# State-space image block: convolution, four-direction scan, and band-limited polynomial MLP

A Trainium2 kernel in raw Bass, and a series of changes to it. Each change is traced through the code, then its result is given.

The kernel runs three phases over eight 64×64 images with 96 channels: `pre_phase` normalises, projects and convolves, `scan_phase` runs a selective scan in four directions, and `post_phase` sums the directions, gates, projects and applies an MLP between an upsampling and a downsampling. Each phase records one `Queue` per engine; every op adds one to its queue's semaphore and returns a mark, a semaphore with a count, that later ops wait on. `DmaRing` deals DMAs over six semaphores on SP and lets each semaphore have one DMA in flight. In `post_phase`, `gather` sums 32 staged pieces per image into `y`, using two slots of `tmp` that later hold `sq` and `rs`, while `resample` moves the previous image through `t1`, `xu`, `hs` and `t2`. The two are generators stepped by a driver loop, and entries of `free` carry the marks that protect reused buffers.

## The inputs

The reference program's inputs, by name, type and shape:

~~~text
x: float32 [8, 64, 64, 96]
L0_conv_in_proj_w: float32 [384, 96]
L0_conv_conv_w: float32 [192, 1, 3, 3]
L0_conv_conv_b: float32 [192]
L0_conv_x_proj_w: float32 [4, 38, 192]
L0_conv_dt_proj_w: float32 [4, 192, 6]
L0_conv_dt_proj_b: float32 [4, 192]
L0_conv_A_logs: float32 [768, 16]
L0_conv_Ds: float32 [768]
L0_conv_ln_g: float32 [192]
L0_conv_ln_b: float32 [192]
L0_conv_out_proj_w: float32 [96, 192]
L1_conv_W1: float32 [384, 96]
L1_conv_b1: float32 [384]
L1_conv_W2: float32 [96, 384]
L1_conv_b2: float32 [96]
L1_conv_coef: float32 [384, 3]
~~~

## The kernel

This version passes the check below.

~~~python
from contextlib import ExitStack
import numpy as np
import concourse.bass as bass
from concourse import mybir
ALU = mybir.AluOpType
ACT = mybir.ActivationFunctionType
AX = mybir.AxisListType
F32 = mybir.dt.float32
F32R = mybir.dt.float32r
NB = 8
HW = 64
L = HW * HW
C = 96
ND = 192
NS = 16
NK = 4
NR = 6
HID = 384
PADW = HW + 2
TC = 1024
NCH = L // TC
NG = 4
NJ = 3
YLAG = 3
FILL = ["x_pe", "x_ac", "x_ve", "dt_pe", "dt_ac0", "dt_ac1", "dt_ac2", "dt_ve", "dt_mul",
        "rep00_pe", "rep00_ac", "rep01_pe", "rep01_ac", "bc00_pe", "bc00_ac", "bc01_pe", "bc01_ac",
        "bc10_pe", "bc10_ac", "bc11_pe", "bc11_ac", "bc20_pe", "bc20_ac", "bc21_pe", "bc21_ac",
        "rep10_pe", "rep10_ac", "rep11_pe", "rep11_ac"]
NEW_CHUNK = [(0, "x_pe"), (1, "x_ac x_ve"), (2, "dt_pe"), (3, "dt_ac0 dt_ac1 dt_ac2"),
             (4, "dt_ve dt_mul rep00_pe rep01_pe"), (6, "rep00_ac rep01_ac"), (7, "bc00_pe bc01_pe"),
             (8, "bc00_ac bc01_ac bc10_pe bc11_pe"), (9, "bc10_ac bc11_ac rep10_pe rep11_pe"),
             (10, "rep10_ac rep11_ac bc20_pe bc21_pe"), (11, "bc20_ac bc21_ac"), (12, "rep20_pe rep21_pe"),
             (13, "rep20_ac rep21_ac"), (16, "rep30_pe rep31_pe"), (17, "rep30_ac rep31_ac")]
SAME_CHUNK = [(1, "dt_pe"), (2, "dt_ac0 dt_ac1 dt_ac2"), (3, "dt_ve dt_mul"), (6, "bc00_pe bc01_pe"),
              (7, "bc00_ac bc01_ac"), (8, "bc10_pe bc11_pe"), (9, "bc10_ac bc11_ac"), (10, "bc20_pe bc21_pe"),
              (11, "bc20_ac bc21_ac")]
NEXT_IMAGE = [(7, "x_pe"), (8, "x_ac x_ve"), (9, "dt_pe"), (10, "dt_ac0 dt_ac1 dt_ac2"),
              (11, "dt_ve dt_mul bc00_pe bc01_pe bc00_ac bc01_ac rep00_pe rep01_pe rep00_ac rep01_ac"),
              (12, "bc10_pe bc11_pe bc10_ac bc11_ac"), (13, "bc20_pe bc21_pe bc20_ac bc21_ac"),
              (14, "rep10_pe rep11_pe rep10_ac rep11_ac"), (15, "rep20_pe rep21_pe"), (16, "rep20_ac rep21_ac"),
              (18, "rep30_pe rep31_pe"), (19, "rep30_ac rep31_ac")]
FIRST_CHUNK = [(4, "dt_pe"), (5, "dt_ac0 dt_ac1 dt_ac2 dt_ve dt_mul"), (8, "bc00_pe bc01_pe"),
               (9, "bc00_ac bc01_ac bc10_pe bc11_pe"), (10, "bc10_ac bc11_ac bc20_pe bc21_pe"), (11, "bc20_ac bc21_ac")]
CARRY_LAG = 2
UPLAG, BACKLAG = 1, 2
DLU_ON_VE = (0, 0, 0, 0)
class Queue:
    def __init__(self, sem):
        self.sem = sem
        self.n = 0
        self.items = []
        self.waited = {}
    def wait(self, *marks):
        for m in marks:
            if m is None:
                continue
            sem, count = m
            if self.waited.get(sem.num, 0) < count:
                self.waited[sem.num] = count
                self.items.append((0, sem, count))
    def op(self, fn, *marks):
        self.wait(*marks)
        self.n += 1
        self.items.append((1, fn, self.sem, 1))
        return (self.sem, self.n)
    def emit(self, eng):
        for it in self.items:
            if it[0] == 0:
                eng.wait_ge(it[1], it[2])
            elif it[0] == 2:
                eng.preload_act_table_set("natural_log_exp_and_others")
            else:
                it[1](eng).then_inc(it[2], it[3])
class DmaRing:
    def __init__(self, queue, sems):
        self.queue = queue
        self.sems = sems
        self.counts = [0] * len(sems)
        self.i = 0
    def dma(self, out, in_, *marks):
        k = self.i % len(self.sems)
        self.i += 1
        if self.counts[k]:
            self.queue.wait((self.sems[k], self.counts[k]))
        self.queue.wait(*marks)
        self.counts[k] += 16
        self.queue.items.append((1, lambda e: e.dma_start(out, in_), self.sems[k], 16))
        return (self.sems[k], self.counts[k])
    def drain(self):
        for s, c in zip(self.sems, self.counts):
            if c:
                self.queue.wait((s, c))
class Phase:
    def __init__(self, nc, ctx, name):
        def sem(x):
            return ctx.enter_context(nc.semaphore(f"{name}_{x}"))
        self.nc = nc
        self.pe, self.ve, self.ac, self.po, self.sp = (Queue(sem(x)) for x in ("pe", "ve", "ac", "po", "sp"))
        self.ld = DmaRing(self.sp, [sem(f"ld{i}") for i in range(6)])
        self.st = DmaRing(self.sp, [sem(f"st{i}") for i in range(6)])
    def run(self):
        self.ld.drain()
        self.st.drain()
        with self.nc.Block() as block:
            @block.sync
            def _(e):
                self.sp.emit(e)
            @block.tensor
            def _(e):
                self.pe.emit(e)
            @block.vector
            def _(e):
                self.ve.emit(e)
            @block.scalar
            def _(e):
                self.ac.emit(e)
            @block.gpsimd
            def _(e):
                self.po.emit(e)
def pre_phase(nc, P, T, S):
    win, cwr, cww, cb, gmat, eps = (T(n, s) for n, s in (
        ("win", [C, 2 * ND]), ("cwr", [C, 9, C]), ("cww", [C, 9]), ("cb", [C, 2]), ("gmat", [C, C]), ("eps", [C, 1])))
    wtap = [T(f"wtap{i}", [C, 9, C], F32R) for i in range(2)]
    wins = [T(f"wins{i}", [C, 2 * ND], F32R) for i in range(2)]
    m_w = [P.ld.dma(win[:], S["winT"]), P.ld.dma(cwr[:], S["cwr"]), P.ld.dma(cb[:], S["cb"]),
           P.ld.dma(cww[:], S["cww"]), P.ld.dma(gmat[:], S["gmat"])]
    m_eps = P.ve.op(lambda e: e.memset(eps[:], 1e-5))
    m = P.ve.op(lambda e: e.tensor_copy(wins[0][:], win[:]), *m_w)
    m = P.ve.op(lambda e: e.tensor_tensor(wins[1][:], win[:], wins[0][:], ALU.subtract), m)
    for t in range(9):
        m = P.ve.op(lambda e, t=t: e.tensor_tensor(cwr[:, t, :], win[:, 0:C], cwr[:, t, :], ALU.mult), *m_w)
    m = P.ve.op(lambda e: e.tensor_copy(wtap[0][:], cwr[:]), m)
    m_tap = P.ve.op(lambda e: e.tensor_tensor(wtap[1][:], cwr[:], wtap[0][:], ALU.subtract), m)
    xt = [T(f"xt{i}", [C, L]) for i in range(2)]
    xp = [[T(f"xp{i}{j}", [C, PADW, PADW], F32R) for j in range(2)] for i in range(2)]
    xc = [T(f"xc{i}", [C, PADW, PADW]) for i in range(2)]
    NX = 6
    xs = T("xs", [C, NX, 1024])
    st = T("st", [C, 8, 6])
    mv = T("mv", [C, 8])
    ps = S["psum"]
    m_pad = []
    for t in (xp[0][0], xp[0][1], xc[0], xp[1][0], xp[1][1], xc[1]):
        a = t[:].bitcast(F32) if t.dtype == F32R else t[:]
        m_pad += [P.po.op(lambda e, v=v: e.memset(v, 0.0)) for v in (a[:, 0, :], a[:, PADW - 1, :], a[:, 1:HW + 1, 0:1], a[:, 1:HW + 1, HW + 1:PADW])]
    ps_free = [None] * 8
    xs_free = [None] * NX
    free = {}
    count = [0, 0]
    late = []
    def bank():
        g = count[0] % 8
        count[0] += 1
        return g, ps_free[g]
    def slot():
        x = count[1] % NX
        count[1] += 1
        return x, xs_free[x]
    def store(x, name, b, half, q, m):
        xs_free[x] = P.st.dma(S[name][b, half, :, q * 1024:(q + 1) * 1024], xs[:, x, :], m)
    def load(b):
        s = b % 2
        free[("x", b)] = P.ld.dma(xt[s][:], S["xT"][b], free.get(("xt", s)))
    def stats(b):
        s = b % 2
        for i in range(8):
            m = P.ve.op(lambda e, i=i: e.bn_stats(st[:, i, :], xt[s][:, i * 512:(i + 1) * 512]), free[("x", b)])
        m = P.ve.op(lambda e: e.bn_aggr(mv[:, 0:2], st[:].rearrange("p a b -> p (a b)")), m, free.get("mv"))
        m = P.ve.op(lambda e: e.scalar_tensor_tensor(mv[:, 1:2], mv[:, 0:1], mv[:, 0:1], mv[:, 1:2], ALU.mult, ALU.add), m)
        g, fr = bank()
        m = P.pe.op(lambda e: e.matmul(ps[g][0:C, 0:2], gmat[:], mv[:, 0:2], start=True, stop=True), m, m_w[4], fr)
        m = ps_free[g] = P.ve.op(lambda e: e.tensor_copy(mv[:, 2:4], ps[g][0:C, 0:2]), m)
        m = P.ve.op(lambda e: e.scalar_tensor_tensor(mv[:, 4:5], mv[:, 2:3], mv[:, 2:3], mv[:, 3:4], ALU.mult, ALU.subtract), m)
        m = P.ac.op(lambda e: e.activation(mv[:, 5:6], mv[:, 4:5], ACT.Ln, bias=eps[:], scale=-1.0), m, m_eps)
        m = P.ac.op(lambda e: e.activation(mv[:, 6:7], mv[:, 5:6], ACT.Exp, scale=-0.5), m)
        free[("norm", b)] = P.ve.op(lambda e: e.scalar_tensor_tensor(mv[:, 7:8], mv[:, 2:3], -1.0, mv[:, 6:7], ALU.mult, ALU.mult), m)
    def normalise(b):
        s = b % 2
        v = xt[s][:].rearrange("p (h w) -> p h w", w=HW)
        m = free["mv"] = P.ac.op(lambda e: e.activation(xt[s][:], xt[s][:], ACT.Identity, bias=mv[:, 7:8], scale=mv[:, 6:7]),
                                 free[("norm", b)])
        hi, lo = (t[:, 1:HW + 1, 1:HW + 1] for t in xp[s])
        m = P.po.op(lambda e: e.tensor_copy(hi, v), m, free.get(("xp", s)), *m_pad)
        m = P.po.op(lambda e: e.tensor_tensor(lo, v, hi, ALU.subtract), m)
        free[("xt", s)] = free[("xn", b)] = m
    def product(o, w, x, first, last):
        def mm(e):
            for i, (p, q) in enumerate(((0, 0), (0, 1), (1, 0))):
                r = e.matmul(o, w[p], x[q], start=first and i == 0, stop=last and i == 2)
            return r
        return mm
    def project(b, col, h0, fn):
        s = b % 2
        g, fr = bank()
        m = P.pe.op(product(ps[g][0:C, :], [w[:, col:col + C] for w in wins],
                            [x[:, h0 + 1:h0 + 9, 1:HW + 1] for x in xp[s]], True, True), free[("xn", b)], m_tap, fr)
        ps_free[g] = m = fn(g, m)
        return m
    def inner(b):
        s = b % 2
        for r in range(8):
            to = xc[s][:, r * 8 + 1:r * 8 + 9, 1:HW + 1]
            free[("xc", b, r)] = project(b, C, r * 8, lambda g, m, to=to: P.ac.op(
                lambda e: e.copy(to, ps[g][0:C, :].rearrange("p (h w) -> p h w", w=HW)), m, free.get(("xc", s)), *m_pad))
    def conv_pe(b, q):
        s = b % 2
        x, fx = slot()
        for r in range(2):
            h0 = q * 16 + r * 8
            g, fr = bank()
            def mm(e, g=g, h0=h0):
                for t in range(9):
                    i = product(ps[g][0:C, :], [w[:, t, :] for w in wtap],
                                [v[:, h0 + t // 3:h0 + t // 3 + 8, t % 3:t % 3 + HW] for v in xp[s]], t == 0, t == 8)(e)
                return i
            m = P.pe.op(mm, free[("xn", b)], m_tap, fr)
            free[("xp", s)] = m
            m = ps_free[g] = P.ac.op(lambda e, g=g, r=r: e.activation(
                xs[:, x, r * 512:(r + 1) * 512], ps[g][0:C, :], ACT.Silu, bias=cb[:, 0:1]), m, fx, *m_w)
        store(x, "xa", b, 0, q, m)
    def gate(b, half, q):
        x, fx = slot()
        for r in range(2):
            m = project(b, ND + half * C, q * 16 + r * 8, lambda g, m, r=r: P.ac.op(
                lambda e: e.activation(xs[:, x, r * 512:(r + 1) * 512], ps[g][0:C, :], ACT.Silu), m, fx))
        free[("xp", b % 2)] = (P.pe.sem, P.pe.n)
        store(x, "sz", b, half, q, m)
    def conv_ve(b, q):
        s = b % 2
        x, fx = slot()
        acc = xs[:, x, :].rearrange("p (h w) -> p h w", w=HW)
        m = None
        for t in range(9):
            v = xc[s][:, q * 16 + t // 3:q * 16 + t // 3 + 16, t % 3:t % 3 + HW]
            if t == 0:
                m = P.ve.op(lambda e, v=v: e.tensor_scalar(acc, v, cww[:, 0:1], None, ALU.mult), fx,
                            free[("xc", b, min(7, 2 * q + 2))], *m_w)
            else:
                m = P.ve.op(lambda e, v=v, t=t: e.scalar_tensor_tensor(acc, v, cww[:, t:t + 1], acc, ALU.mult, ALU.add), m)
        free[("xc", s)] = m
        def silu():
            m2 = P.ac.op(lambda e: e.activation(xs[:, x, :], xs[:, x, :], ACT.Silu, bias=cb[:, 1:2]), m, *m_w)
            store(x, "xa", b, 1, q, m2)
        late.append(silu)
    load(0)
    if NB > 1:
        load(1)
    stats(0)
    normalise(0)
    for b in range(NB):
        inner(b)
        for q in range(4):
            conv_pe(b, q)
            if late:
                late.pop(0)()
            conv_ve(b, q)
            for half in range(2):
                gate(b, half, q)
            if q == 0 and b + 1 < NB:
                stats(b + 1)
            if q == 1 and b + 1 < NB:
                normalise(b + 1)
                if b + 2 < NB:
                    load(b + 2)
    late.pop(0)()
    P.run()
def scan_phase(nc, P, T, S):
    wx = T("wx", [C, NK, 2, C])
    dtw = T("dtw", [38, NK * ND])
    dtb = T("dtb", [C, NK * 2])
    ndtb = T("ndtb", [C, NK * 2])
    c20 = T("c20", [C, 1])
    am = T("am", [128, NK * 2 * NJ * NG])
    selb = T("selb", [C, 8, 128], F32R)
    seld = T("seld", [C, NJ, 128])
    sely = T("sely", [128, 32])
    rep = T("rep", [128, NG, 2, TC])
    selbf = rep[0:C, 0, 0, :].rearrange("p (a b) -> p a b", b=128)
    m_c = [P.ld.dma(wx[:], S["wx"]), P.ld.dma(dtw[32:38, :], S["dtw"]), P.ld.dma(dtb[:], S["dtb"]),
           P.ld.dma(am[:], S["alog"]), P.ld.dma(selbf, S["selb"]),
           P.ld.dma(seld[:], S["seld"]), P.ld.dma(sely[:], S["sely"])]
    P.ac.items.append((2,))
    m = P.ac.op(lambda e: e.activation(am[:], am[:], ACT.Exp), *m_c)
    m_am = P.ac.op(lambda e: e.mul(am[:], am[:], -1.0), m)
    m_sel = P.ve.op(lambda e: e.tensor_copy(selb[:], selbf), *m_c)
    m_c20 = P.ve.op(lambda e: e.memset(c20[:], 20.0))
    m_nb = P.ve.op(lambda e: e.tensor_scalar(ndtb[:], dtb[:], -1.0, 20.0, ALU.mult, ALU.add))
    u = T("u", [C, 2, L])
    yt = T("yt", [C, TC])
    NRING = 6
    dlr = T("dlr", [128, NRING, TC])
    dur = T("dur", [128, NRING, TC])
    NE, NH, NC_ = 4, 3, 6
    E = T("E", [128, NE, TC])
    H = T("H", [128, NH, TC])
    HC = T("HC", [128, NC_, TC])
    dl = T("dl", [C, TC])
    dlu = T("dlu", [C, TC])
    sx = T("sx", [C, TC], F32R)
    dts = T("dts", [38, TC])
    car = T("car", [128, 2 * NJ * NG])
    psum = S["psumall"]
    stage = [psum[:, 0:1024], psum[:, 1024:2048], psum[:, 2048:3072]]
    dbs = T("dbs", [128, 2, TC])
    dbu = [dbs[:, 0, :], dbs[:, 1, :]]
    yps = psum[:, 3072:4096]
    free = {}
    stage_idle = [0, 1, 2]
    def view(t, k, half, t0):
        if k % 2 == 0:
            return t[:, half, t0:t0 + TC]
        return t[:, half, :].rearrange("p (h w) -> p w h", w=HW)[:, t0 // HW:(t0 + TC) // HW, :]
    def viewn(t, k, half, t0, n):
        if k % 2 == 0:
            return t[:, half, t0:t0 + n]
        return t[:, half, :].rearrange("p (h w) -> p w h", w=HW)[:, t0 // HW:(t0 + n) // HW, :]
    def shaped(ap, k):
        return ap if k % 2 == 0 else ap.rearrange("p (w h) -> p w h", h=HW)
    def next_stage():
        i = stage_idle.pop(0)
        return i, free.get(("stage", i))
    def stage_done(i, m):
        stage_idle.append(i)
        free[("stage", i)] = m
    steps = [(b, k, ci, half) for b in range(NB) for k in range(NK) for ci in range(NCH) for half in range(2)]
    m_u = {}
    rep_ready = {}
    rep_used = {(0, 0): m_sel}
    slots = {}
    u_reads = []
    def t_of(k, ci):
        return TC * (ci if k < 2 else NCH - 1 - ci)
    def load_u(b):
        m_u[b] = [P.ld.dma(u[:, h, :], S["xa"][b, h], *u_reads) for h in range(2)]
    def prep(n):
        b, k, ci, half = steps[n]
        t0 = t_of(k, ci)
        st = {}
        kk = k * 2 + half
        def x_pe():
            i, fr = next_stage()
            def mm(e):
                for sub in range(2):
                    for h in range(2):
                        r = e.matmul(stage[i][0:C, sub * 512:(sub + 1) * 512], wx[:, k, h, :],
                                     viewn(u, k, h, t0 + sub * 512, 512), start=(h == 0), stop=(h == 1))
                return r
            st["x"] = i, P.pe.op(mm, fr, *m_u[b], *m_c)
            u_reads.append(st["x"][1])
        def x_ac():
            i, m = st["x"]
            st_x["dts"] = P.ac.op(lambda e: e.copy(dts[32:38, :], stage[i][32:38, :]), m, free.get("dts"))
            st["sx"] = P.ac.op(lambda e: e.copy(sx[:], stage[i][0:C, :]), m, free.get("sx"))
        def x_ve():
            i, _ = st["x"]
            m = P.ve.op(lambda e: e.tensor_tensor(sx[64:96, :], stage[i][64:96, :], sx[64:96, :], ALU.subtract),
                        st["sx"], st_x["dts"])
            st_x["sx"] = m
            stage_done(i, m)
        def rep_pe(g, c):
            i, fr = next_stage()
            def mm(e):
                for sub in range(2):
                    r = e.matmul(stage[i][:, sub * 512:(sub + 1) * 512], selb[:, 2 * g + c, :],
                                 sx[:, sub * 512:(sub + 1) * 512], start=True, stop=True)
                return r
            free["sx"] = m = P.pe.op(mm, fr, st_x["sx"], m_sel)
            st[("rep", g, c)] = i, m
        def rep_ac(g, c):
            i, m = st[("rep", g, c)]
            rep_ready[(g, c)] = P.ac.op(lambda e: e.copy(rep[:, g, c, :], stage[i][:]), m, rep_used.get((g, c)))
            stage_done(i, rep_ready[(g, c)])
        def dt_pe():
            i, fr = next_stage()
            def mm(e):
                for sub in range(2):
                    r = e.matmul(stage[i][0:C, sub * 512:(sub + 1) * 512],
                                 dtw[32:38, k * ND + half * C:k * ND + (half + 1) * C],
                                 dts[32:38, sub * 512:(sub + 1) * 512], start=True, stop=True)
                return r
            free["dts"] = m = P.pe.op(mm, fr, st_x["dts"], *m_c)
            st["dt"] = i, m
        def dt_ac0():
            i, m = st["dt"]
            st["relu"] = P.ac.op(lambda e: e.activation(dlu[:], stage[i][0:C, :], ACT.Relu, bias=ndtb[:, kk:kk + 1],
                                                        scale=-1.0), m, free.get("dlu"), m_nb)
        def dt_ac1():
            st["exp"] = P.ac.op(lambda e: e.activation(dlu[:], dlu[:], ACT.Exp, bias=c20[:], scale=-1.0),
                                st["relu"], m_c20)
        def dt_ac2():
            st["ln"] = P.ac.op(lambda e: e.activation(dlu[:], dlu[:], ACT.Ln, bias=1.0), st["exp"])
        def dt_ve():
            i, _ = st["dt"]
            m = P.ve.op(lambda e: e.scalar_tensor_tensor(dl[:], stage[i][0:C, :], dtb[:, kk:kk + 1], dlu[:],
                                                         ALU.add, ALU.max), st["ln"], free.get("dl"))
            st["dl"] = m
            stage_done(i, m)
        def dt_mul():
            q = P.ve if DLU_ON_VE[n % 4] else P.po
            st["dlu"] = q.op(lambda e: e.tensor_tensor(shaped(dlu[:], k), shaped(dl[:], k), view(u, k, half, t0),
                                                       ALU.mult), st["dl"], *m_u[b])
            u_reads.append(st["dlu"])
        def bc_pe(j, c):
            src, key = ((dl, "dl"), (dlu, "dlu"))[c]
            i, fr = next_stage()
            def mm(e):
                for sub in range(2):
                    x = e.matmul(stage[i][:, sub * 512:(sub + 1) * 512], seld[:, j, :],
                                 src[:, sub * 512:(sub + 1) * 512], start=True, stop=True)
                return x
            free[key] = m = P.pe.op(mm, fr, st[key])
            st[("bc", j, c)] = i, m
        def bc_ac(j, c):
            r = (NJ * n + j) % NRING
            dst, key = ((dlr, "dl"), (dur, "dlu"))[c]
            i, m = st[("bc", j, c)]
            slots[(n, j, key)] = ma = P.ac.op(lambda e: e.copy(dst[:, r, :], stage[i][:]), m, free.get((key, "ring", r)))
            stage_done(i, ma)
        fs = {"x_pe": x_pe, "x_ac": x_ac, "x_ve": x_ve, "dt_pe": dt_pe, "dt_ac0": dt_ac0, "dt_ac1": dt_ac1,
              "dt_ac2": dt_ac2, "dt_ve": dt_ve, "dt_mul": dt_mul}
        for c in range(2):
            for j in range(NJ):
                fs[f"bc{j}{c}_pe"] = lambda j=j, c=c: bc_pe(j, c)
                fs[f"bc{j}{c}_ac"] = lambda j=j, c=c: bc_ac(j, c)
            for g in range(NG):
                fs[f"rep{g}{c}_pe"] = lambda g=g, c=c: rep_pe(g, c)
                fs[f"rep{g}{c}_ac"] = lambda g=g, c=c: rep_ac(g, c)
        return fs
    st_x = {}
    def unit(n, g, j, un):
        b, k, ci, half = steps[n]
        r = (NJ * n + j) % NRING
        ae = ((k * 2 + half) * NJ + j) * NG + g
        e_ = un % NE
        m_e = P.ac.op(lambda e: e.activation(E[:, e_, :], dlr[:, r, :], ACT.Exp, scale=am[:, ae:ae + 1]),
                      slots[(n, j, "dl")], free.get(("E", e_)), m_am)
        if g == NG - 1:
            free[("dl", "ring", r)] = m_e
        d_ = un % 2
        m_d = P.ve.op(lambda e: e.tensor_tensor(dbu[d_], dur[:, r, :], rep[:, g, 0, :], ALU.mult),
                      slots[(n, j, "dlu")], rep_ready[(g, 0)], free.get(("dbu", d_)))
        if g == NG - 1:
            free[("dlu", "ring", r)] = m_d
        rep_used[(g, 0)] = m_d
        if pending:
            pending.pop()()
        pending.append(lambda: unit_tail(n, g, j, un, m_e, m_d))
    def unit_tail(n, g, j, un, m_e, m_d):
        b, k, ci, half = steps[n]
        cc = (half * NJ + j) * NG + g
        e_, h_, c_, d_ = un % NE, un % NH, un % NC_, un % 2
        init = 0.0 if ci == 0 else car[:, cc:cc + 1]
        if k < 2:
            def scan(e):
                return e.tensor_tensor_scan(H[:, h_, :], E[:, e_, :], dbu[d_], init, ALU.mult, ALU.add)
            last = TC - 1
        else:
            def scan(e):
                return e.tensor_tensor_scan(H[:, h_, ::-1], E[:, e_, ::-1], dbu[d_][:, ::-1], init, ALU.mult, ALU.add)
            last = 0
        m_h = P.ve.op(scan, m_d, m_e, free.get(("H", h_)), free.get(("Hcar", h_)), free.get(("car", cc)))
        free[("dbu", d_)] = m_h
        free[("E", e_)] = m_h
        m_p = P.po.op(lambda e: e.tensor_tensor(HC[:, c_, :], H[:, h_, :], rep[:, g, 1, :], ALU.mult),
                      m_h, rep_ready[(g, 1)], free.get(("HC", c_)))
        rep_used[(g, 1)] = m_p
        free[("H", h_)] = m_p
        def carry():
            free[("car", cc)] = free[("Hcar", h_)] = P.ac.op(
                lambda e: e.copy(car[:, cc:cc + 1], H[:, h_, last:last + 1]), m_h)
        if ci < NCH - 1:
            at(un + CARRY_LAG, carry)
        group.append((c_, j, m_p))
        if j == NJ - 1:
            items = list(group)
            group.clear()
            def mm(e):
                for sub in range(2):
                    for (c, jj, _) in items:
                        x = e.matmul(yps[32 * jj:32 * jj + 32, sub * 512:(sub + 1) * 512], sely[:],
                                     HC[:, c, sub * 512:(sub + 1) * 512], start=(g == 0), stop=(g == NG - 1))
                return x
            def ysum():
                m = P.pe.op(mm, m_p, free.get("yps") if g == 0 else None)
                for (c, _, _) in items:
                    free[("HC", c)] = m
                free["ydone"] = m
            at(un + YLAG, ysum)
    group = []
    pending = []
    events = {}
    def at(when, fn):
        events.setdefault(when, []).append(fn)
    def yout(n):
        b, k, ci, half = steps[n]
        t0 = t_of(k, ci)
        m = P.ac.op(lambda e: e.copy(yt[:], yps[0:C, :]), free["ydone"], free.get("yt"))
        free["yps"] = m
        free["yt"] = P.st.dma(S["yk"][b, k, half, :, t0:t0 + TC], yt[:], m)
    load_u(0)
    fs = prep(0)
    for name in FILL:
        fs[name]()
    for g in (2, 3):
        for c in range(2):
            at(6 * g - 12, fs[f"rep{g}{c}_pe"])
            at(6 * g - 11, fs[f"rep{g}{c}_ac"])
    un = 0
    for n, (b, k, ci, half) in enumerate(steps):
        at(un + 12 + YLAG, lambda n=n: yout(n))
        if n + 1 < len(steps):
            nb, _, _, nh = steps[n + 1]
            fs = prep(n + 1)
            if nb != b:
                u_done = list(u_reads)
                u_reads.clear()
                m_u[nb] = [P.ld.dma(u[:, h, :], S["xa"][nb, h], *u_done) for h in range(2)]
            plan = NEXT_IMAGE if nb != b else NEW_CHUNK if nh == 0 else FIRST_CHUNK if (k, ci) == (0, 0) else SAME_CHUNK
            for x, names in plan:
                for name in names.split():
                    at(un + x, fs[name])
        for x in range(12):
            unit(n, x // NJ, x % NJ, un)
            for f in events.pop(un, ()):
                f()
            un += 1
    pending.pop()()
    while events:
        for f in events.pop(min(events)):
            f()
    P.run()
def skewed(count, *stages):
    for t in range(count + len(stages) - 1):
        for s in reversed(range(len(stages))):
            if 0 <= t - s < count:
                stages[s](t - s)
        yield
def post_phase(nc, P, T, S):
    jm = T("jm", [C, C])
    lng = T("lng", [C, 2])
    lnb = T("lnb", [C, 2])
    eps = T("eps2", [C, 1])
    wo = T("wo", [C, 2, 128])
    w1t = T("w1t", [C, HID])
    b1 = T("b1", [128, 3])
    w2s = T("w2s", [128, 3, 128])
    co = T("co", [128, 3, 3])
    b2 = T("b2", [1, C])
    ut = T("ut", [128, 128])
    dn = T("dn", [128, 128])
    g2 = T("g2", [C, C])
    one = T("one", [128, 64])
    ds = T("ds", [C, 2, NK])
    dsum = T("dsum", [C, 2])
    y = T("y", [128, 2, L])
    x1 = T("x1", [128, HW, C])
    t1 = T("t1", [128, C * 128])
    t2 = T("t2", [128, 128, C])
    tmp = T("tmp", [C, 2, 1024])
    sz = T("szt", [C, 2, 2, 512])
    sq = tmp[:, 0, :].rearrange("p (a l) -> p a l", a=2)
    rs = tmp[:, 1, :].rearrange("p (a l) -> p a l", a=2)
    xu = [T(f"xu{i}", [C, 2, 512], F32R) for i in range(2)]
    hs = T("hs", [128, 2, 3, 512])
    s12 = T("s12", [128, 2, C])
    cm = T("cm", [C, 8])
    w1s = [T(f"w1s{i}", [C, 2, HID], F32R) for i in range(2)]
    w1f = T("w1f", [C, HID])
    b1p = T("b1p", [128, 2, 3])
    b1a = T("b1a", [128, 2, 3])
    cr = T("cr", [1, C])
    w2t = t2[:, 0:3, :]
    m_c = [P.ld.dma(a, S[n]) for a, n in ((jm[:], "jmat"), (lng[:], "lng"), (lnb[:], "lnb"), (wo[:], "woT"),
                                          (w1t[:], "w1T"), (b1[:], "b1"), (w2t, "w2T"),
                                          (co[:], "coef"), (b2[:], "b2"), (ut[0:64, :], "upT"), (ut[64:128, :], "upT"),
                                          (dn[:], "dnT"), (g2[:], "gmat2"), (ds[:], "ds"))]
    m_eps = P.ve.op(lambda e: e.memset(eps[:], 1e-5))
    m_one = P.ve.op(lambda e: e.memset(one[:], 1.0))
    m_ds = P.ve.op(lambda e: e.tensor_reduce(dsum[:], ds[:], AX.X, ALU.add), *m_c)
    m = P.ve.op(lambda e: e.memset(w2s[:], 0.0))
    m_w2s = P.ve.op(lambda e: e.tensor_copy(w2s[:, :, 0:C], w2t), m)
    ps = S["psum"]
    ps_free = [None] * 8
    turn = [0]
    free = {}
    done = {}
    def bank():
        g = turn[0] % 8
        turn[0] += 1
        return g, ps_free[g]
    def matmuls(g, fr, calls, *marks):
        def mm(e):
            for (o, l, r, first, last) in calls:
                x = e.matmul(o, l, r, start=first, stop=last)
            return x
        return P.pe.op(mm, fr, *marks)
    g, fr = bank()
    m = matmuls(g, fr, [(ps[g][0:1, 0:C], co[:, i, 0:1], w2t[:, i, :], i == 0, i == 2) for i in range(3)], *m_c)
    free["t2"] = m_r = ps_free[g] = P.ve.op(lambda e: e.tensor_tensor(cr[:], ps[0][0:1, 0:C], b2[:], ALU.add), m, m_w2s)
    def parts(o, w, x, first=True, last=True):
        return [(o, w[p], x[q], first and i == 0, last and i == 2) for i, (p, q) in enumerate(((0, 0), (0, 1), (1, 0)))]
    def gather(b):
        p = b % 2
        lo, hi = 64 * p, 64 * p + 64
        xb = x1[lo:hi, :, :]
        m_x1 = P.ld.dma(xb.rearrange("p w c -> p (w c)"), S["xh"][b], free.get(("x1", p)))
        m_y = []
        st = {}
        m_0 = [P.ld.dma(y[0:C, h, :], S["yk"][b, 0, h], free.get("y")) for h in range(2)]
        terms = [(h, k, part) for h in range(2) for k in (2, 0, 1, 3) for part in range(4)]
        def load(n):
            h, k, part = terms[n]
            src = S["yk"][b, k, h] if k else S["xa"][b, h]
            st[n] = P.ld.dma(tmp[:, n % 2, :], src[:, part * 1024:(part + 1) * 1024], free.get(("tmp", n % 2)),
                             free.get(("sq", "rs")[n % 2]))
        def add(n):
            h, k, part = terms[n]
            w = tmp[:, n % 2, :]
            if k % 2:
                v = y[0:C, h, :].rearrange("p (h w) -> p w h", w=HW)[:, part * 16:part * 16 + 16, :]
                w = w.rearrange("p (w h) -> p w h", h=HW)
            else:
                v = y[0:C, h, part * 1024:(part + 1) * 1024]
            before = st.get("add", m_0[0])
            if k:
                m = P.ve.op(lambda e: e.tensor_tensor(v, v, w, ALU.add), st[n], before, *m_0)
            else:
                m = P.ve.op(lambda e: e.scalar_tensor_tensor(v, w, dsum[:, h:h + 1], v, ALU.mult, ALU.add),
                            st[n], before, m_ds, *m_0)
            free[("tmp", n % 2)] = st["add"] = m
        yield from skewed(len(terms), load, add)
        m_sum = st["add"]
        def mean(q):
            sl = slice(q * 512, (q + 1) * 512)
            st[("z", q)] = [P.ld.dma(sz[:, q % 2, h, :], S["sz"][b, h, :, sl], free.get(("sz", q % 2))) for h in range(2)]
            g, fr = bank()
            m = matmuls(g, fr, [(ps[g][0:C, :], jm[:], y[0:C, h, sl], h == 0, h == 1) for h in range(2)], m_sum, *m_c)
            for h in range(2):
                m = P.ve.op(lambda e, h=h: e.tensor_tensor(y[0:C, h, sl], y[0:C, h, sl], ps[g][0:C, :], ALU.subtract), m)
            ps_free[g] = m
            st[("sq", q)] = P.ac.op(lambda e: e.activation(sq[:], y[0:C, :, sl], ACT.Square), m, free.get("sq"))
            st[("yc", q)] = m
        def var(q):
            g, fr = bank()
            free["sq"] = m = matmuls(g, fr, [(ps[g][0:C, :], jm[:], sq[:, h, :], h == 0, h == 1) for h in range(2)],
                                     st[("sq", q)])
            s = q % 2
            m = ps_free[g] = P.ac.op(lambda e: e.activation(rs[:, s, :], ps[g][0:C, :], ACT.Ln, bias=eps[:]), m, m_eps,
                                     free.get(("rs", s)))
            st[("rs", q)] = P.ac.op(lambda e: e.activation(rs[:, s, :], rs[:, s, :], ACT.Exp, scale=-0.5), m)
        def scale(q):
            sl = slice(q * 512, (q + 1) * 512)
            s = q % 2
            for h in range(2):
                m = P.ve.op(lambda e, h=h: e.tensor_tensor(y[0:C, h, sl], y[0:C, h, sl], rs[:, s, :], ALU.mult), st[("rs", q)])
            free[("rs", s)] = free["rs"] = m
            for h in range(2):
                m2 = P.ac.op(lambda e, h=h: e.activation(y[0:C, h, sl], y[0:C, h, sl], ACT.Identity,
                                                         bias=lnb[:, h:h + 1], scale=lng[:, h:h + 1]), m, *m_c)
            for h in range(2):
                m = P.po.op(lambda e, h=h: e.tensor_tensor(y[0:C, h, sl], y[0:C, h, sl], sz[:, s, h, :], ALU.mult),
                            m2, *st[("z", q)])
            free[("sz", s)] = st["y2"] = m
        yield from skewed(8, mean, var, scale)
        yv = y[0:C, :, :].rearrange("p a (h w) -> p a w h", w=HW)
        def project(n):
            w0 = 4 * n
            g, fr = bank()
            m = free["y"] = matmuls(g, fr, [(ps[g][lo:hi, w * 128:(w + 1) * 128], yv[:, h, w0 + w, :], wo[:, h, :], h == 0, h == 1)
                                            for w in range(4) for h in range(2)], st["y2"])
            st["x"] = ps_free[g] = P.ve.op(lambda e: e.tensor_tensor(
                xb[:, w0:w0 + 4, :], xb[:, w0:w0 + 4, :],
                ps[g][lo:hi, :].rearrange("p (w c) -> p w c", c=128)[:, :, 0:C], ALU.add), m, m_x1)
        yield from skewed(16, project)
        m_x = done[("x", b)] = st["x"]
        yf = y[lo:hi, :, :].rearrange("p a l -> p (a l)")[:, 0:HW * C]
        xsq = yf.rearrange("p (w c) -> p w c", c=C)
        ma = None
        for i in range(4):
            ma = P.ac.op(lambda e, i=i: e.activation(xsq[:, 16 * i:16 * i + 16, :], xb[:, 16 * i:16 * i + 16, :], ACT.Square),
                         m_x, free["y"])
            yield
        m1 = P.ve.op(lambda e: e.tensor_reduce(s12[lo:hi, 0, :], xb.rearrange("p w c -> p c w"), AX.X, ALU.add), m_x,
                     free.get("s12"))
        yield
        m2 = P.ve.op(lambda e: e.tensor_reduce(s12[lo:hi, 1, :], xsq.rearrange("p w c -> p c w"), AX.X, ALU.add), ma)
        free["y"] = m2
        yield
        g, fr = bank()
        m = free["s12"] = matmuls(g, fr, [(ps[g][0:C, i:i + 1], s12[lo:hi, i, :], one[lo:hi, 0:1], True, True) for i in range(2)],
                                  m1, m2, m_one)
        m = ps_free[g] = P.ve.op(lambda e, g=g: e.tensor_copy(cm[:, 0:2], ps[g][0:C, 0:2]), m, free.get("cm"))
        g, fr = bank()
        m = matmuls(g, fr, [(ps[g][0:C, 0:2], g2[:], cm[:, 0:2], True, True)], m)
        m = ps_free[g] = P.ve.op(lambda e, g=g: e.tensor_copy(cm[:, 2:4], ps[g][0:C, 0:2]), m)
        m = P.ve.op(lambda e: e.scalar_tensor_tensor(cm[:, 4:5], cm[:, 2:3], cm[:, 2:3], cm[:, 3:4], ALU.mult, ALU.subtract), m)
        yield
        m = P.ac.op(lambda e: e.activation(cm[:, 5:6], cm[:, 4:5], ACT.Ln, bias=eps[:], scale=-1.0), m)
        m = P.ac.op(lambda e: e.activation(cm[:, 6:7], cm[:, 5:6], ACT.Exp, scale=-0.5), m)
        yield
        m = P.ve.op(lambda e: e.scalar_tensor_tensor(cm[:, 7:8], cm[:, 2:3], -1.0, cm[:, 6:7], ALU.mult, ALU.mult), m)
        m_w = P.ve.op(lambda e: e.tensor_scalar(w1f[:], w1t[:], cm[:, 6:7], None, ALU.mult), m)
        m_w = P.ve.op(lambda e: e.tensor_copy(w1s[0][:, p, :], w1f[:]), m_w, free.get(("w1s", p)))
        m_w = P.ve.op(lambda e: e.tensor_tensor(w1s[1][:, p, :], w1f[:], w1s[0][:, p, :], ALU.subtract), m_w)
        yield
        g, fr = bank()
        m = free["cm"] = matmuls(g, fr, [(ps[g][:, i:i + 1], w1t[:, i * 128:(i + 1) * 128], cm[:, 7:8], True, True)
                                         for i in range(3)], m)
        m = ps_free[g] = P.ve.op(lambda e, g=g: e.tensor_tensor(b1p[:, p, :], ps[g][:, 0:3], b1[:], ALU.add), m,
                                 free.get(("b1p", p)))
        m = P.ve.op(lambda e: e.tensor_tensor(b1a[:, p, :], b1p[:, p, :], co[:, :, 2], ALU.mult), m)
        m = P.ve.op(lambda e: e.tensor_tensor(b1a[:, p, :], b1a[:, p, :], co[:, :, 1], ALU.add), m)
        done[("scaled", b)] = (m_w, m)
        yield
    def resample(b):
        p = b % 2
        lo, hi = 64 * p, 64 * p + 64
        xb = x1[lo:hi, :, :]
        m_x = done[("x", b)]
        m_w, m_b = done[("scaled", b)]
        st = {"t1": {}}
        def up_h(n):
            c0 = 4 * n
            g, fr = bank()
            m = matmuls(g, fr, [(ps[g][0:64, i * 128:(i + 1) * 128], xb[:, :, c0 + i], ut[lo:hi, :], True, True)
                                for i in range(4)], m_x)
            to = t1[0:64, c0 * 128:(c0 + 4) * 128]
            if n % 2:
                m = P.ac.op(lambda e: e.copy(to, ps[g][0:64, :]), m, free.get("t1"))
            else:
                m = P.ve.op(lambda e: e.tensor_copy(to, ps[g][0:64, :]), m, free.get("t1"))
            ps_free[g] = st["t1"][n % 2] = m
        yield from skewed(24, up_h)
        t1v = t1[0:64, :].rearrange("p (c h) -> p c h", h=128)
        def up_w(q):
            h0, s = 4 * q, q % 2
            g, fr = bank()
            m = free["t1"] = matmuls(g, fr, [(ps[g][0:C, i * 128:(i + 1) * 128], t1v[:, :, h0 + i], ut[0:64, :], True, True)
                                             for i in range(4)], *st["t1"].values())
            m = P.ac.op(lambda e: e.copy(xu[0][:, s, :], ps[g][0:C, :]), m, free.get(("xu", s)))
            st[("xu", q)] = ps_free[g] = P.ve.op(lambda e: e.tensor_tensor(xu[1][:, s, :], ps[g][0:C, :], xu[0][:, s, :],
                                                                           ALU.subtract), m)
        def hidden(q):
            s = q % 2
            for i in range(3):
                g, fr = bank()
                m = free[("w1s", p)] = free[("xu", s)] = matmuls(
                    g, fr, parts(ps[g][:], [w[:, p, i * 128:(i + 1) * 128] for w in w1s], [x[:, s, :] for x in xu]),
                    st[("xu", q)], m_w)
                m = P.ac.op(lambda e, g=g, i=i: e.activation(hs[:, s, i, :], ps[g][:], ACT.Identity, bias=b1a[:, p, i:i + 1],
                                                             scale=co[:, i, 2:3]), m, m_b, free.get(("hs", s)))
                m = ps_free[g] = P.ve.op(lambda e, g=g, i=i: e.scalar_tensor_tensor(
                    hs[:, s, i, :], ps[g][:], b1p[:, p, i:i + 1], hs[:, s, i, :], ALU.add, ALU.mult), m)
            free[("b1p", p)] = st[("hs", q)] = m
        def back(q):
            s = q % 2
            g, fr = bank()
            m = free[("hs", s)] = matmuls(
                g, fr, [(ps[g][:, i * 128:(i + 1) * 128], hs[:, s, j, i * 128:(i + 1) * 128], w2s[:, j, :], j == 0, j == 2)
                        for i in range(4) for j in range(3)], st[("hs", q)], m_w2s)
            st["t2"] = ps_free[g] = P.ve.op(lambda e: e.tensor_copy(
                t2[:, 4 * q:4 * q + 4, :], ps[g][:].rearrange("p (h c) -> p h c", c=128)[:, :, 0:C]), m, free.get("t2"))
        for q in range(32 + BACKLAG):
            if q < 32:
                up_w(q)
            if q >= BACKLAG:
                back(q - BACKLAG)
            if q >= UPLAG and q - UPLAG < 32:
                hidden(q - UPLAG)
            yield
        t3 = t1
        def down_w(n):
            g, fr = bank()
            m = free["t2"] = matmuls(g, fr, [(ps[g][:, i * 128:(i + 1) * 128], t2[:, :, 4 * n + i], dn[:], True, True)
                                             for i in range(4)], st["t2"])
            st[("t3", n)] = ps_free[g] = P.ac.op(lambda e: e.copy(
                t3[:, n * 256:(n + 1) * 256].rearrange("p (c w) -> p c w", w=64),
                ps[g][:].rearrange("p (c w) -> p c w", w=128)[:, :, 0:64]), m, free["t1"])
        def down_h(n):
            if n % 2 == 0:
                return
            c0 = 4 * n - 4
            g, fr = bank()
            m = matmuls(g, fr, [(ps[g][lo:hi, :], dn[:, 0:64], t3[:, c0 * 64:(c0 + 8) * 64], True, False),
                                (ps[g][lo:hi, :], one[0:1, :], cr[0:1, c0:c0 + 8].unsqueeze(2).to_broadcast([1, 8, 64]),
                                 False, True)], st[("t3", n)], st[("t3", n - 1)], m_r)
            st["pe"] = m
            xc = xb[:, :, c0:c0 + 8].rearrange("p w c -> p c w")
            st["out"] = ps_free[g] = P.ve.op(lambda e: e.tensor_tensor(
                xc, xc, ps[g][lo:hi, :].rearrange("p (c w) -> p c w", w=64), ALU.add), m)
        yield from skewed(24, down_w, down_h)
        free["t1"] = st["pe"]
        free[("x1", p)] = P.st.dma(S["out"][b], xb.rearrange("p w c -> p (w c)"), st["out"])
    for _ in gather(0):
        pass
    for b in range(NB):
        side = gather(b + 1) if b + 1 < NB else iter(())
        for n, _ in enumerate(resample(b)):
            for _ in range(0 if n < 24 else 2 if n < 57 else 1):
                next(side, None)
        for _ in side:
            pass
    P.run()
def build_program(nc, S):
    with ExitStack() as top:
        psum = top.enter_context(nc.psum_tensor("psum", [128, 4096], F32))
        S["psumall"] = psum
        S["psum"] = [psum[:, i * 512:(i + 1) * 512] for i in range(8)]
        for name, shape in (("xa", [NB, 2, C, L]), ("sz", [NB, 2, C, L]), ("yk", [NB, NK, 2, C, L])):
            S[name] = nc.dram_tensor(f"scr_{name}", shape, F32, kind="Internal").ap()
        for name, phase in (("pre", pre_phase), ("scan", scan_phase), ("post", post_phase)):
            with ExitStack() as ctx:
                def T(n, shape, dt=F32):
                    return ctx.enter_context(nc.sbuf_tensor(n, shape, dt))
                phase(nc, Phase(nc, ctx, name), T, S)
def constants():
    f = np.float32
    group = np.kron(np.eye(32), np.ones((3, 3)))
    ni, d = np.meshgrid(np.arange(4), np.arange(32), indexing="ij")
    p = (ni * 32 + d).ravel()
    selb = np.zeros((C, 8, 128), f)
    for g in range(4):
        for c in range(2):
            src = c * 16 + g * 4 + ni.ravel()
            selb[src, 2 * g + c, p] = 1
            selb[64 + src, 2 * g + c, p] = 1
    seld = np.zeros((C, 3, 128), f)
    for j in range(3):
        seld[32 * j + d.ravel(), j, p] = 1
    sely = np.zeros((128, 32), f)
    sely[p, d.ravel()] = 1
    def mask(edge):
        r = np.ones(128)
        r[33:96] = 0
        r[32] = r[96] = edge
        return r
    def operator(edge):
        return np.real(np.fft.ifft(np.fft.fft(np.eye(128), axis=0) * mask(edge)[:, None], axis=0))
    up = 2 * operator(1.0)[:, ::2]
    dn = operator(0.5)[::2, :]
    return {"gmat": (group / 3).astype(f), "gmat2": (group / (3 * L)).astype(f),
            "jmat": np.full((C, C), 1 / ND, f), "selb": selb, "seld": seld, "sely": sely,
            "upT": np.ascontiguousarray(up.T).astype(f),
            "dnT": np.concatenate([dn.T, np.zeros((128, 64))], axis=1).astype(f)}
def lay_out(i):
    k = {n: np.asarray(v) for n, v in i.items()}
    x = k["x"]
    wi = k["L0_conv_in_proj_w"]
    xp = k["L0_conv_x_proj_w"]
    wx = np.zeros((NK, C, ND), np.float32)
    wx[:, 0:32] = xp[:, 6:38]
    wx[:, 32:38] = xp[:, 0:6]
    wx[:, 64:96] = xp[:, 6:38]
    a = {
        "xT": x.reshape(NB, L, C).transpose(0, 2, 1),
        "xh": x.reshape(NB, HW, HW * C),
        "winT": wi.T,
        "cwr": np.broadcast_to(k["L0_conv_conv_w"].reshape(ND, 9)[0:C].T[None], (C, 9, C)),
        "cww": k["L0_conv_conv_w"].reshape(ND, 9)[C:],
        "cb": k["L0_conv_conv_b"].reshape(2, C).T,
        "wx": wx.reshape(NK, C, 2, C).transpose(3, 0, 2, 1),
        "dtw": k["L0_conv_dt_proj_w"].transpose(2, 0, 1).reshape(NR, NK * ND),
        "dtb": k["L0_conv_dt_proj_b"].reshape(NK, 2, C).transpose(2, 0, 1).reshape(C, NK * 2),
        "ds": k["L0_conv_Ds"].reshape(NK, 2, C).transpose(2, 1, 0),
        "alog": k["L0_conv_A_logs"].reshape(NK, 2, NJ, 32, NG, 4).transpose(5, 3, 0, 1, 2, 4).reshape(128, -1),
        "lng": k["L0_conv_ln_g"].reshape(2, C).T,
        "lnb": k["L0_conv_ln_b"].reshape(2, C).T,
        "woT": np.pad(k["L0_conv_out_proj_w"].T.reshape(2, C, C).transpose(1, 0, 2), ((0, 0), (0, 0), (0, 32))),
        "w1T": k["L1_conv_W1"].T,
        "b1": k["L1_conv_b1"].reshape(3, 128).T,
        "w2T": k["L1_conv_W2"].T.reshape(3, 128, C).transpose(1, 0, 2),
        "coef": k["L1_conv_coef"].reshape(3, 128, 3).transpose(1, 0, 2),
        "b2": k["L1_conv_b2"].reshape(1, C),
    }
    return {n: np.ascontiguousarray(v) for n, v in a.items()}
def kernel(**inputs):
    import concourse.bacc as _bacc
    from concourse.bass_utils import run_bass_kernel_spmd as _run
    data = lay_out(inputs)
    data.update(constants())
    nc = _bacc.Bacc("TRN2", target_bir_lowering=False, num_devices=1)
    arrays, S = {}, {}
    for name, a in data.items():
        arrays[f"in_{name}"] = a
        S[name] = nc.dram_tensor(f"in_{name}", a.shape, mybir.dt.from_np(a.dtype), kind="ExternalInput").ap()
    S["out"] = nc.dram_tensor("out_0_dram", (NB, HW, HW * C), F32, kind="ExternalOutput").ap()
    build_program(nc, S)
    r = _run(nc, [arrays], core_ids=[0])
    return np.asarray(r.results[0]["out_0_dram"]).reshape(NB, HW, HW, C)
~~~

## The check

Each version is built for the chip and then run in the instruction-level simulator with its race detector on. The run must end, and the outputs must be finite and agree with the reference within bounds. A version can fail by a data race (a PSUM bank conflict among them), a semaphore race, a deadlock, NaN or inf, wrong values, a read of memory that it has not written, or a refusal by the build. The simulator fills memory that was never written with NaN and refuses most reads of bytes that still belong to an earlier tile.

## Change 1, to the kernel above

~~~diff
--- before.py
+++ after.py
@@ -42,7 +42,7 @@
 FIRST_CHUNK = [(4, "dt_pe"), (5, "dt_ac0 dt_ac1 dt_ac2 dt_ve dt_mul"), (8, "bc00_pe bc01_pe"),
                (9, "bc00_ac bc01_ac bc10_pe bc11_pe"), (10, "bc10_ac bc11_ac bc20_pe bc21_pe"), (11, "bc20_ac bc21_ac")]
 CARRY_LAG = 2
-UPLAG, BACKLAG = 1, 2
+UPLAG, BACKLAG = 1, 3
 DLU_ON_VE = (0, 0, 0, 0)
 class Queue:
     def __init__(self, sem):
@@ -608,14 +608,16 @@
         st = {}
         m_0 = [P.ld.dma(y[0:C, h, :], S["yk"][b, 0, h], free.get("y")) for h in range(2)]
         terms = [(h, k, part) for h in range(2) for k in (2, 0, 1, 3) for part in range(4)]
+        ring = t2[0:C, :, :].rearrange("p a c -> p (a c)").rearrange("p (n l) -> p n l", l=1024) if b == 0 else tmp
+        nr = 12 if b == 0 else 2
         def load(n):
             h, k, part = terms[n]
             src = S["yk"][b, k, h] if k else S["xa"][b, h]
-            st[n] = P.ld.dma(tmp[:, n % 2, :], src[:, part * 1024:(part + 1) * 1024], free.get(("tmp", n % 2)),
-                             free.get(("sq", "rs")[n % 2]))
+            old = (free.get("t2"),) if b == 0 else (free.get(("sq", "rs")[n % 2]),)
+            st[n] = P.ld.dma(ring[:, n % nr, :], src[:, part * 1024:(part + 1) * 1024], st.get(("tmp", n % nr)), *old)
         def add(n):
             h, k, part = terms[n]
-            w = tmp[:, n % 2, :]
+            w = ring[:, n % nr, :]
             if k % 2:
                 v = y[0:C, h, :].rearrange("p (h w) -> p w h", w=HW)[:, part * 16:part * 16 + 16, :]
                 w = w.rearrange("p (w h) -> p w h", h=HW)
@@ -653,7 +655,7 @@
             s = q % 2
             for h in range(2):
                 m = P.ve.op(lambda e, h=h: e.tensor_tensor(y[0:C, h, sl], y[0:C, h, sl], rs[:, s, :], ALU.mult), st[("rs", q)])
-            free[("rs", s)] = free["rs"] = m
+            free[("rs", s)] = m
             for h in range(2):
                 m2 = P.ac.op(lambda e, h=h: e.activation(y[0:C, h, sl], y[0:C, h, sl], ACT.Identity,
                                                          bias=lnb[:, h:h + 1], scale=lng[:, h:h + 1]), m, *m_c)
@@ -717,7 +719,6 @@
         lo, hi = 64 * p, 64 * p + 64
         xb = x1[lo:hi, :, :]
         m_x = done[("x", b)]
-        m_w, m_b = done[("scaled", b)]
         st = {"t1": {}}
         def up_h(n):
             c0 = 4 * n
@@ -731,6 +732,7 @@
                 m = P.ve.op(lambda e: e.tensor_copy(to, ps[g][0:64, :]), m, free.get("t1"))
             ps_free[g] = st["t1"][n % 2] = m
         yield from skewed(24, up_h)
+        m_w, m_b = done[("scaled", b)]
         t1v = t1[0:64, :].rearrange("p (c h) -> p c h", h=128)
         def up_w(q):
             h0, s = 4 * q, q % 2
@@ -759,7 +761,8 @@
                 g, fr, [(ps[g][:, i * 128:(i + 1) * 128], hs[:, s, j, i * 128:(i + 1) * 128], w2s[:, j, :], j == 0, j == 2)
                         for i in range(4) for j in range(3)], st[("hs", q)], m_w2s)
             st["t2"] = ps_free[g] = P.ve.op(lambda e: e.tensor_copy(
-                t2[:, 4 * q:4 * q + 4, :], ps[g][:].rearrange("p (h c) -> p h c", c=128)[:, :, 0:C]), m, free.get("t2"))
+                t2[:, 4 * q:4 * q + 4, :], ps[g][:].rearrange("p (h c) -> p h c", c=128)[:, :, 0:C]), m, free.get("t2"),
+                    free.get("t2x"))
         for q in range(32 + BACKLAG):
             if q < 32:
                 up_w(q)
@@ -791,15 +794,20 @@
         yield from skewed(24, down_w, down_h)
         free["t1"] = st["pe"]
         free[("x1", p)] = P.st.dma(S["out"][b], xb.rearrange("p w c -> p (w c)"), st["out"])
-    for _ in gather(0):
+    side = gather(0)
+    while ("x", 0) not in done:
+        next(side)
+    for b in range(NB):
+        for n, _ in enumerate(resample(b)):
+            if n == 22:
+                for _ in side:
+                    pass
+            if n == 24:
+                side = gather(b + 1) if b + 1 < NB else iter(())
+            for _ in range(1 + (n % 4 == 0) + (n > 58)):
+                next(side, None)
+    for _ in side:
         pass
-    for b in range(NB):
-        side = gather(b + 1) if b + 1 < NB else iter(())
-        for n, _ in enumerate(resample(b)):
-            for _ in range(0 if n < 24 else 2 if n < 57 else 1):
-                next(side, None)
-        for _ in side:
-            pass
     P.run()
 def build_program(nc, S):
     with ExitStack() as top:
~~~

The change gives image 0 a twelve-slot staging ring in `t2`, keys the slot marks `load` looks up in `st`, drops the `free["rs"]` mark, raises `BACKLAG` and starts `resample` earlier. Two things are to be checked: whether each `load` into a reused `ring` slot is ordered after the `add` that last read it, and whether later images' loads into `tmp` follow the last reads of `rs`.

`load` asks for `st.get(("tmp", n % nr))`, while `add` still ends with `free[("tmp", n % 2)] = st["add"] = m`. These are different dictionaries, so the lookup gives `None` for every n. With `nr = 12`, `load(12)` (h = 0, k = 3, part 0) rewrites slot 0 of `t2`, which `add(0)` reads. Its waits on SP are `free.get("t2")`, the vector op `m_r` that stands before `add(0)`, and its own ring semaphore. Seventeen DMAs precede `load(0)`, so `load(0)`, `load(6)` and `load(12)` are numbers 17, 23 and 29, all on `ld5`, and `load(12)` waits for the 64 that `load(6)` leaves. Neither count depends on `add(0)`, so the DMA may overwrite slot 0 under that read.

For `rs`, `free.get("rs")` is now empty, but SP has first waited on `free.get("y")` for `m_0`. That mark is `m2`, which stands behind `scale(7)` on the vector queue, so this place holds. The lost key also leaves `load(2)` of image 1 unordered against its `add(0)` in `tmp`; that load stands behind image 0's on SP, so `t2` is met first.

Verdict: it fails with a data race.

Result: the version failed with a data race.

~~~text
RaceCondition: Single-core race (core 0)
WRITE(t2) without proper synchronization with prior op READ(t2) which is DVE instruction #6944, but this WRITE is only synchronized with DVE instructions through #6943. The current op is SDMA packets on HWDGE queue of SP (qSPDynamicHW) engines 0,1,2,3,4,5,6,7,8,9,10,11,12,13,14,15 (#449 on engine 0).
Prior Instruction I-76753 : DVE TensorTensor wait:S[post_ld4]>=48 out=[dt.float32@y_set:[[8192, 96], [1, 1024]]] in=[dt.float32@y_set:[[8192, 96], [1, 1024]], dt.float32@t2_set:[[12288, 96], [1, 1024]]] op=AluOpType.add  update:S[post_ve]++1
[cut]
~~~

## Change 2, to the kernel above

~~~diff
--- before.py
+++ after.py
@@ -42,7 +42,7 @@
 FIRST_CHUNK = [(4, "dt_pe"), (5, "dt_ac0 dt_ac1 dt_ac2 dt_ve dt_mul"), (8, "bc00_pe bc01_pe"),
                (9, "bc00_ac bc01_ac bc10_pe bc11_pe"), (10, "bc10_ac bc11_ac bc20_pe bc21_pe"), (11, "bc20_ac bc21_ac")]
 CARRY_LAG = 2
-UPLAG, BACKLAG = 1, 2
+UPLAG, BACKLAG = 1, 3
 DLU_ON_VE = (0, 0, 0, 0)
 class Queue:
     def __init__(self, sem):
@@ -608,14 +608,16 @@
         st = {}
         m_0 = [P.ld.dma(y[0:C, h, :], S["yk"][b, 0, h], free.get("y")) for h in range(2)]
         terms = [(h, k, part) for h in range(2) for k in (2, 0, 1, 3) for part in range(4)]
+        ring = t2[0:C, :, :].rearrange("p a c -> p (a c)").rearrange("p (n l) -> p n l", l=1024) if b == 0 else tmp
+        nr = 12 if b == 0 else 2
         def load(n):
             h, k, part = terms[n]
             src = S["yk"][b, k, h] if k else S["xa"][b, h]
-            st[n] = P.ld.dma(tmp[:, n % 2, :], src[:, part * 1024:(part + 1) * 1024], free.get(("tmp", n % 2)),
-                             free.get(("sq", "rs")[n % 2]))
+            old = (free.get("t2"),) if b == 0 else (free.get(("sq", "rs")[n % 2]),)
+            st[n] = P.ld.dma(ring[:, n % nr, :], src[:, part * 1024:(part + 1) * 1024], st.get(("tmp", n % nr)), *old)
         def add(n):
             h, k, part = terms[n]
-            w = tmp[:, n % 2, :]
+            w = ring[:, n % nr, :]
             if k % 2:
                 v = y[0:C, h, :].rearrange("p (h w) -> p w h", w=HW)[:, part * 16:part * 16 + 16, :]
                 w = w.rearrange("p (w h) -> p w h", h=HW)
@@ -627,8 +629,16 @@
             else:
                 m = P.ve.op(lambda e: e.scalar_tensor_tensor(v, w, dsum[:, h:h + 1], v, ALU.mult, ALU.add),
                             st[n], before, m_ds, *m_0)
-            free[("tmp", n % 2)] = st["add"] = m
-        yield from skewed(len(terms), load, add)
+            st[("tmp", n % nr)] = st["add"] = m
+            if b == 0:
+                free["t2x"] = m
+        for n in range(nr - 1):
+            load(n)
+        for n in range(len(terms)):
+            if n + nr - 1 < len(terms):
+                load(n + nr - 1)
+            add(n)
+            yield
         m_sum = st["add"]
         def mean(q):
             sl = slice(q * 512, (q + 1) * 512)
@@ -717,7 +727,6 @@
         lo, hi = 64 * p, 64 * p + 64
         xb = x1[lo:hi, :, :]
         m_x = done[("x", b)]
-        m_w, m_b = done[("scaled", b)]
         st = {"t1": {}}
         def up_h(n):
             c0 = 4 * n
@@ -731,6 +740,7 @@
                 m = P.ve.op(lambda e: e.tensor_copy(to, ps[g][0:64, :]), m, free.get("t1"))
             ps_free[g] = st["t1"][n % 2] = m
         yield from skewed(24, up_h)
+        m_w, m_b = done[("scaled", b)]
         t1v = t1[0:64, :].rearrange("p (c h) -> p c h", h=128)
         def up_w(q):
             h0, s = 4 * q, q % 2
@@ -759,7 +769,8 @@
                 g, fr, [(ps[g][:, i * 128:(i + 1) * 128], hs[:, s, j, i * 128:(i + 1) * 128], w2s[:, j, :], j == 0, j == 2)
                         for i in range(4) for j in range(3)], st[("hs", q)], m_w2s)
             st["t2"] = ps_free[g] = P.ve.op(lambda e: e.tensor_copy(
-                t2[:, 4 * q:4 * q + 4, :], ps[g][:].rearrange("p (h c) -> p h c", c=128)[:, :, 0:C]), m, free.get("t2"))
+                t2[:, 4 * q:4 * q + 4, :], ps[g][:].rearrange("p (h c) -> p h c", c=128)[:, :, 0:C]), m, free.get("t2"),
+                    free.get("t2x"))
         for q in range(32 + BACKLAG):
             if q < 32:
                 up_w(q)
@@ -791,15 +802,20 @@
         yield from skewed(24, down_w, down_h)
         free["t1"] = st["pe"]
         free[("x1", p)] = P.st.dma(S["out"][b], xb.rearrange("p w c -> p (w c)"), st["out"])
-    for _ in gather(0):
+    side = gather(0)
+    while ("x", 0) not in done:
+        next(side)
+    for b in range(NB):
+        for n, _ in enumerate(resample(b)):
+            if n == 22:
+                for _ in side:
+                    pass
+            if n == 24:
+                side = gather(b + 1) if b + 1 < NB else iter(())
+            for _ in range(1 + (n % 4 == 0) + (n > 58)):
+                next(side, None)
+    for _ in side:
         pass
-    for b in range(NB):
-        side = gather(b + 1) if b + 1 < NB else iter(())
-        for n, _ in enumerate(resample(b)):
-            for _ in range(0 if n < 24 else 2 if n < 57 else 1):
-                next(side, None)
-        for _ in side:
-            pass
     P.run()
 def build_program(nc, S):
     with ExitStack() as top:
~~~

The change stages image 0's terms through a twelve-slot ring in `t2` with loads issued ahead, keeps slot marks in `st`, raises `BACKLAG`, and interleaves `gather` with `resample` differently. Two things are to be checked: whether `done[("scaled", b)]` is set before `resample` reads it for every image, and whether each `load` follows the last reads of its bytes in `tmp` or `t2`.

`resample` reads `done[("scaled", b)]` after `skewed(24, up_h)`, whose 24 yields are steps 0 to 23. At step 22 the driver runs `for _ in side:` to the end, so `gather(b)`, whose last lines set that key, is finished two steps earlier. For b ≥ 1 that generator started at step 24 of `resample(b - 1)`; steps 24 to 83 call it 60 + 15 + 25 = 100 times, and its 32 + 10 + 16 + 10 yields need 69. The key is there for every image.

`load(n + nr - 1)` writes slot `(n - 1) % nr`, last read by `add(n - 1)`, which left its mark in `st` under `("tmp", (n - 1) % nr)` one pass before. SP waits for it. First touches use `old`: image 0 waits on `m_r`, which itself waits for the matmul on `w2t` and for `m_w2s`. A later image's `load(0)` waits on `free["sq"]`, the `var(7)` matmul, and `load(1)` on `free["rs"]`, the last multiply by `rs`. Every load follows the reads of its bytes.

Verdict: it passes the check.

Result: the version passed the check.

## Change 3, on top of change 2

~~~diff
--- before.py
+++ after.py
@@ -42,7 +42,7 @@
 FIRST_CHUNK = [(4, "dt_pe"), (5, "dt_ac0 dt_ac1 dt_ac2 dt_ve dt_mul"), (8, "bc00_pe bc01_pe"),
                (9, "bc00_ac bc01_ac bc10_pe bc11_pe"), (10, "bc10_ac bc11_ac bc20_pe bc21_pe"), (11, "bc20_ac bc21_ac")]
 CARRY_LAG = 2
-UPLAG, BACKLAG = 1, 3
+UPLAG, BACKLAG = 1, 2
 DLU_ON_VE = (0, 0, 0, 0)
 class Queue:
     def __init__(self, sem):
@@ -727,6 +727,7 @@
         lo, hi = 64 * p, 64 * p + 64
         xb = x1[lo:hi, :, :]
         m_x = done[("x", b)]
+        m_w, m_b = done[("scaled", b)]
         st = {"t1": {}}
         def up_h(n):
             c0 = 4 * n
@@ -740,7 +741,6 @@
                 m = P.ve.op(lambda e: e.tensor_copy(to, ps[g][0:64, :]), m, free.get("t1"))
             ps_free[g] = st["t1"][n % 2] = m
         yield from skewed(24, up_h)
-        m_w, m_b = done[("scaled", b)]
         t1v = t1[0:64, :].rearrange("p (c h) -> p c h", h=128)
         def up_w(q):
             h0, s = 4 * q, q % 2
@@ -802,20 +802,15 @@
         yield from skewed(24, down_w, down_h)
         free["t1"] = st["pe"]
         free[("x1", p)] = P.st.dma(S["out"][b], xb.rearrange("p w c -> p (w c)"), st["out"])
-    side = gather(0)
-    while ("x", 0) not in done:
-        next(side)
+    for _ in gather(0):
+        pass
     for b in range(NB):
+        side = gather(b + 1) if b + 1 < NB else iter(())
         for n, _ in enumerate(resample(b)):
-            if n == 22:
-                for _ in side:
-                    pass
-            if n == 24:
-                side = gather(b + 1) if b + 1 < NB else iter(())
-            for _ in range(1 + (n % 4 == 0) + (n > 58)):
+            for _ in range(0 if n < 24 else 2 if n < 57 else 1):
                 next(side, None)
-    for _ in side:
-        pass
+        for _ in side:
+            pass
     P.run()
 def build_program(nc, S):
     with ExitStack() as top:
~~~

The change restores the earlier driver loop, the lookup of `done[("scaled", b)]` at the start of `resample` and `BACKLAG` of 2, keeping the `t2` ring. Two things are to be checked: whether the first loads into `tmp` of each later image follow the previous image's last reads of `sq` and `rs`, and whether `back` writes `t2` only after image 0's `add` calls have read the ring.

For b ≥ 1, `nr` is 2 and `st` starts empty, so the first two loads rest on `old`. `load(0)` fills `tmp[:, 0, :]`, the bytes of `sq`, and waits on `free["sq"]`, which each `var` sets to the PE matmul reading `sq`. `load(1)` fills the bytes of `rs` and waits on `free["rs"]`, which each `scale` sets to its second multiply by `rs`. `gather(0)` runs out before the loop, and each pass ends with `for _ in side:`, so both marks are those of q = 7. The Trainium skill, page "PSUM — Partial Sum Buffer", states that the VectorE queue is strict FIFO and that matmuls complete in program order, so q = 0 to 6 are covered too.

The copy in `back` waits on `free.get("t2x")`, which image 0's `add` rewrites 32 times and which ends as `add(31)`. Each `add` after the first waits on `before`, the preceding `add`, so that one mark stands for all 32 reads of the ring. `gather(0)` has set it before `resample(0)` builds any copy.

Verdict: it passes the check.

Result: the version passed the check.

## Change 4, on top of change 2

~~~diff
--- before.py
+++ after.py
@@ -613,11 +613,10 @@
         def load(n):
             h, k, part = terms[n]
             src = S["yk"][b, k, h] if k else S["xa"][b, h]
-            old = (free.get("t2"),) if b == 0 else (free.get(("sq", "rs")[n % 2]),)
-            st[n] = P.ld.dma(ring[:, n % nr, :], src[:, part * 1024:(part + 1) * 1024], st.get(("tmp", n % nr)), *old)
+            st[n] = P.ld.dma(tmp[:, n % 2, :], src[:, part * 1024:(part + 1) * 1024], free.get(("tmp", n % 2)))
         def add(n):
             h, k, part = terms[n]
-            w = ring[:, n % nr, :]
+            w = tmp[:, n % 2, :]
             if k % 2:
                 v = y[0:C, h, :].rearrange("p (h w) -> p w h", w=HW)[:, part * 16:part * 16 + 16, :]
                 w = w.rearrange("p (w h) -> p w h", h=HW)
@@ -629,16 +628,8 @@
             else:
                 m = P.ve.op(lambda e: e.scalar_tensor_tensor(v, w, dsum[:, h:h + 1], v, ALU.mult, ALU.add),
                             st[n], before, m_ds, *m_0)
-            st[("tmp", n % nr)] = st["add"] = m
-            if b == 0:
-                free["t2x"] = m
-        for n in range(nr - 1):
-            load(n)
-        for n in range(len(terms)):
-            if n + nr - 1 < len(terms):
-                load(n + nr - 1)
-            add(n)
-            yield
+            free[("tmp", n % 2)] = st["add"] = m
+        yield from skewed(len(terms), load, add)
         m_sum = st["add"]
         def mean(q):
             sl = slice(q * 512, (q + 1) * 512)
~~~

The change returns every image's staging to the two slots of `tmp` with `skewed` loads, which pass `free[("tmp", n % 2)]` as their one mark. Two things are to be checked: whether a later image's loads into `tmp` are ordered after the previous image's last reads of `sq` and `rs`, and whether `done[("x", b)]` is set before `resample` reads it under the new step count of `gather`.

In `gather(b + 1)` the two `m_0` DMAs stand before `load(0)` on SP and wait on `free.get("y")`. `gather(b)` is drained at step 22 and its successor starts at step 24, so that mark is `m2`, the second `tensor_reduce`. It waits on `ma`, the squares, which follow `m_x` and so `project`; `project` waits on `st["y2"]` from `scale(7)`. The multiply by `rs` there waits on the `Exp` and `Ln` that follow the `var(7)` matmul reading `sq`. The Trainium skill, page "PSUM — Partial Sum Buffer", states that the VectorE queue is strict FIFO, so the multiplies of earlier q are done as well. SP cannot reach `load(0)` before these reads. Inside an image, `load(n)` waits on `add(n - 2)`, the last reader of its slot.

`skewed(len(terms), load, add)` yields 33 times, then come 10 and 16, so `done[("x", b)]` is set by the 60th `next`. Steps 24 to 83 of `resample(b - 1)` make 60 + 15 + 25 = 100 calls. Image 0 is stepped until `("x", 0)` is in `done`.

Verdict: it passes the check.

Result: the version passed the check.
